# A change to a kernel

A Trainium2 kernel in raw Bass. Each change is traced through the code before it is run; then its result is given, and at the end why.

## The inputs

From the reference program:

~~~python
kernel_name = 'mk_adaln_ffn_d2_seqx_r4_7b47c7'
~~~

The reference program's inputs, by name, type and shape:

~~~text
x: float32 [16, 256, 256]
fside_16xSxS_0: float32 [16, 256, 256]
cond_64: float32 [16, 64]
mask_BxS_bk0: bool [16, 256]
L0_cond_g_in: float32 [256]
L0_cond_null_attn_bias: float32 [16]
L0_cond_Wq: float32 [256, 1024]
L0_cond_Wkv: float32 [256, 128]
L0_cond_Wo: float32 [1024, 256]
L0_cond_g_out: float32 [256]
L0_ffn_router_w: float32 [8, 256]
L0_ffn_W1: float32 [8, 256, 1024]
L0_ffn_b1: float32 [8, 1024]
L0_ffn_W2: float32 [8, 1024, 256]
L0_ffn_b2: float32 [8, 256]
L1_cond_wt: float32 [8, 256]
L1_cond_wg: float32 [8, 64]
L1_cond_w_gate: float32 [8, 256, 128]
L1_cond_w_up: float32 [8, 256, 128]
L1_cond_w_down: float32 [8, 128, 256]
L1_cond_sw_gate: float32 [256, 256]
L1_cond_sw_up: float32 [256, 256]
L1_cond_sw_down: float32 [256, 256]
L1_ffn_gate_w: float32 [8, 256]
L1_ffn_gate_b: float32 [8]
L1_ffn_expert_w: float32 [8, 256, 256]
L1_ffn_expert_b: float32 [8, 256]
~~~

## The kernel

This version passes the check below. Parts that the changes do not touch are left out, as marked.

~~~python
import numpy as np
def kernel_body(
    nc, x, side, cond_t, null_kv, mask, g_in, null_bias, wq, wkv, wo, router_t,
    w1, b1, w2, b2, wt_t, wg_t, moe_gate, moe_up, moe_down, sw_gate, sw_up, sw_down,
    gate_w_t, gate_b, expert_w_t, expert_b, g_out, out,
):
    from contextlib import ExitStack
    import concourse.bass as bass
    from concourse import mybir
    F32 = mybir.dt.float32
    BF16 = mybir.dt.bfloat16
    F16 = mybir.dt.float16
# ... lines 13 to 17 left out
    P = 128
    B, S, D = 16, 256, 256
    KD = D // P
    NB = S // P
    T = B * S
    NC = T // P
# ... lines 24 to 35 left out
    NF = FF // P
# ... lines 37 to 43 left out
    E1, M1 = 8, 128
# ... lines 45 to 47 left out
    TILES2 = -(-((2 * T + E1 * (P - 1)) // P) // RT) * RT
# ... lines 49 to 51 left out
    with ctx:
        def sb(name, shape, dt=F32):
            return ctx.enter_context(nc.sbuf_tensor(name, shape, dt))
        def sem(name):
            return ctx.enter_context(nc.semaphore(name))
        psum = ctx.enter_context(nc.psum_tensor("psum", [P, 8, 512], F32))
        bank = [psum[:, k, :] for k in range(8)]
        tokens = sb("tokens", [P, NC, D])
        big_w = sb("big_w", [P, E0 * KD * FF])
        arena = sb("arena", [P, 23216])
# ... lines 62 to 64 left out
            def take(self, *shape, rows=P):
                n = int(np.prod(shape))
                ap = self.base[0:rows, self.at:self.at + n]
                self.at += n
                assert self.at <= self.base.shape[1], self.at
                if len(shape) == 2:
                    ap = ap.rearrange("p (a b) -> p a b", b=shape[1])
                if len(shape) == 3:
                    ap = ap.rearrange("p (a b c) -> p a b c", b=shape[1], c=shape[2])
                return ap
        ident = sb("ident", [P, P])
        ones = sb("ones", [P, P])
        before = sb("before", [P, P])
# ... lines 78 to 93 left out
        router_g = sb("router_g", [P, KD, 32])
# ... lines 95 to 203 left out
        NTC = 8
# ... lines 205 to 284 left out
        V = Arena(big_w)
        mgu_s = V.take(KD, E1, 2 * M1)
        sg_s = V.take(KD, NSH * M1)
        su_s = V.take(KD, NSH * M1)
        md_s = V.take(E1 + NSH, D)
        wt_s = V.take(KD, E1)
        wg_s = V.take(E1, rows=64)
        cond_s = V.take(B, rows=64)
        cgo = V.take(B, E1)
        cg = V.take(B, E1)
        x2 = tokens
        NOH = 4
# ... lines 297 to 307 left out
        NU = NC // 2
        N = Arena(arena)
        p_s = N.take(NC, D)
        yg = [N.take(D) for _ in range(NU)]
# ... lines 312 to 322 left out
        c_y = [N.take(D) for _ in range(RT)]
        N.at = NC * D
        yk = [N.take(2 * NB, D) for _ in range(RT)]
        z_s = [N.take(NB, D) for _ in range(RT)]
        z_t = [N.take(KD, S) for _ in range(RT)]
        ge = [N.take(NB, D) for _ in range(2)]
        res = [N.take(NB, D) for _ in range(RT)]
        pooled = N.take(KD)
        flog = [N.take(E2) for _ in range(RT)]
        ftop = [N.take(8) for _ in range(RT)]
        fdiff = [N.take(1) for _ in range(RT)]
        gsort = [N.take(2) for _ in range(RT)]
        gb_half = N.take(E2)
        flogs = N.take(B, E2)
        gate = N.take(B, E2)
        flower = N.take(B, E2)
        feq1 = N.take(B, E2)
        feq2 = N.take(B, E2)
        fmax1 = N.take(B)
        fmax2 = N.take(B)
        fcnt1 = N.take(B)
        fcnt2 = N.take(B)
        fmany = N.take(1)
        Q = Arena(arena[:, E0 * NF * D:])
        glog = Q.take(NC, E1)
        gnm = Q.take(NC)
        gex = Q.take(NC, E1)
        gsum = Q.take(NC)
        ghit = Q.take(NC, E1)
        gtop = Q.take(NC)
        m1 = Q.take(NC)
        m2 = Q.take(NC)
        oh1 = Q.take(E1, NC)
        oh2 = Q.take(E1, NC)
        both = Q.take(E1, NC)
        seg2 = Q.take(E1, NC)
        run2 = Q.take(E1, NC)
        rank2 = Q.take(E1, NC)
        prod2 = Q.take(E1, NC)
        w_k = sb("w_k", [P, 2, NC])
        pos_k = Q.take(NC, 2)
        hi_k = Q.take(NC).bitcast(F16).rearrange("p (k c) -> p k c", k=2)
        lo_k = Q.take(NC).bitcast(F16).rearrange("p (k c) -> p k c", k=2)
        tok_h = Q.take(NC // 2).bitcast(F16)
        ntile2 = Q.take(E1)
        tcum2 = Q.take(E1)
# ... lines 369 to 374 stand in the diff
        token2_i = sb("token2_i", [P, NC], I32)
        pos_k_i = sb("pos_k_i", [P, NC, 2], I32)
        hi_k_i = Q.take(2 * NC).bitcast(I32).rearrange("p (c k) -> p c k", k=2)
        tile_e2, row_tok2 = tile_e, row_tok
        d_top = [sb(f"d_top{k}", [P, 8], mybir.dt.uint32) for k in range(RT)]
        many_i = sb("many_i", [P, 1], I32)
        h_dram = nc.dram_tensor("h_sorted_from", [T, D], F32, kind="Internal").ap()
        h_late = nc.dram_tensor("h_late", [1 + B * QL, D], F32, kind="Internal").ap()
        y_late = nc.dram_tensor("y_late", [TILES_L * P, D], F32, kind="Internal").ap()
        x1_dram = nc.dram_tensor("x1", [T, D], F32, kind="Internal").ap()
        z_kept = nc.dram_tensor("z_kept", [B, P, KD * S], F32, kind="Internal").ap()
        y2_dram = nc.dram_tensor("y2_sorted", [TILES2 * P, D], F32, kind="Internal").ap()
        y_dram = nc.dram_tensor("y_sorted", [TILES * P, D], F32, kind="Internal").ap()
        ld_x = [sem(f"ld_x{k}") for k in range(4)]
        ld_w = sem("ld_w")
        ld_bias = sem("ld_bias")
        ld_wo = sem("ld_wo")
        ld_mask = sem("ld_mask")
        ld_w1 = sem("ld_w1")
        ld_w2 = sem("ld_w2")
        ld_b = sem("ld_b")
        ld_v = sem("ld_v")
        const = sem("const")
        gconst = sem("gconst")
        early = sem("early")
        gsetup = sem("gsetup")
        gch0 = sem("gch0")
        slots = sem("slots")
        setup = sem("setup")
        xvar = sem("xvar")
        xsd = sem("xsd")
        xnorm = sem("xnorm")
        x_ps = sem("x_ps")
        x_ev = sem("x_ev")
        k_ps = sem("k_ps")
        k_ev = sem("k_ev")
        q_ps = sem("q_ps")
        q_ev = sem("q_ev")
        v_ps = sem("v_ps")
        v_ev = sem("v_ev")
        scores = sem("scores")
        simmed = sem("simmed")
        exped = sem("exped")
        recip = sem("recip")
        normed = sem("normed")
        turned = sem("turned")
        pt_ev = sem("pt_ev")
        pv = sem("pv")
        at_ev = sem("at_ev")
        last_ps = sem("last_ps")
        at_done = sem("at_done")
        o_ps = sem("o_ps")
        o_ev = sem("o_ev")
        dch = sem("dch")
        ovar = sem("ovar")
        osd = sem("osd")
        hnorm = sem("hnorm")
        h_ps = sem("h_ps")
        h_ev = sem("h_ev")
        h_st = [sem(f"h_st{k}") for k in range(4)]
        lg_ps = sem("lg_ps")
        lsub = sem("lsub")
        lexp = sem("lexp")
        cpart = sem("cpart")
        csum = sem("csum")
        tie_in = sem("tie_in")
        tie_ps = sem("tie_ps")
        onehot = sem("onehot")
        tab_ps = sem("tab_ps")
        tab_ps2 = sem("tab_ps2")
        onehot2 = sem("onehot2")
        table = sem("table")
        got = [sem(f"got{k}") for k in range(2)]
        g_ps = sem("g_ps")
        g_ev = sem("g_ev")
        up_ps = sem("up_ps")
        up_ev = sem("up_ev")
        t_ps = sem("t_ps")
        t_eva = sem("t_eva")
        t_evd = sem("t_evd")
        dn_ps = sem("dn_ps")
        dn_ev = sem("dn_ev")
        y_st = [sem(f"y_st{k}") for k in range(2)]
        cgc = sem("cgc")
        cg_ps = sem("cg_ps")
        a_add = sem("a_add")
        a_x1 = sem("a_x1")
        a_t = sem("a_t")
        a_tc = sem("a_tc")
        a_gu = sem("a_gu")
        a_lk = sem("a_lk")
# ... lines 466 to 471 stand in the diff
        tie_ps2 = sem("tie_ps2")
        c_g = sem("c_g")
        c_gc = sem("c_gc")
        c_up = sem("c_up")
        c_lk = sem("c_lk")
        c_lkd = sem("c_lkd")
        c_md = sem("c_md")
        c_mt = sem("c_mt")
        c_mtc = sem("c_mtc")
        c_dn = sem("c_dn")
        c_yc = sem("c_yc")
        d_z1 = sem("d_z1")
        d_z = sem("d_z")
        d_zt = sem("d_zt")
        d_ztc = sem("d_ztc")
        d_keep = [sem(f"d_keep{k}") for k in range(RT)]
        d_back = sem("d_back")
        d_log = sem("d_log")
        d_gt = sem("d_gt")
        d_lg = sem("d_lg")
        d_ch = sem("d_ch")
        d_sub = sem("d_sub")
        d_exp = sem("d_exp")
        d_ok = sem("d_ok")
        d_e = sem("d_e")
        d_ge = sem("d_ge")
        d_r1 = sem("d_r1")
        d_res = sem("d_res")
        d_all = sem("d_all")
        f_r = sem("f_r")
        ld_x2 = [sem(f"ld_x2{k}") for k in range(4)]
        a_got = [sem(f"a_got{k}") for k in range(4)]
        a_st = [sem(f"a_st{k}") for k in range(2)]
        c_got = [sem(f"c_got{k}") for k in range(3)]
        c_st = [sem(f"c_st{k}") for k in range(3)]
        d_got = [sem(f"d_got{k}") for k in range(3)]
        d_st = [sem(f"d_st{k}") for k in range(3)]
        held = sem("held")
        paced = sem("paced")
        rep_ok = sem("rep_ok")
        ld_vg = sem("ld_vg")
        l_sub, l_e, l_p, l_t, l_tc, l_pv = simmed, exped, normed, turned, pt_ev, pv
        l_ac, l_oc, l_ht, l_htc, l_lg, late_qk = at_ev, o_ev, h_ps, h_ev, lg_ps, scores
        l_hs, l_bp, l_pen, null_got = h_st
        lt_ps, lt_ev, l_in, l_out, l_rows, l_beat, l_won, l_rep = cpart, csum, tie_in, tie_ps, recip, at_done, last_ps, v_ps
# ... lines 517 to 541 left out
        def unit(v):
            c = 4 * v if v < NU // 2 else 4 * (v - NU // 2) + 1
            return slice(c, c + NB + 1, NB), (c, c + NB)
        NULL_UNITS = {11: (0, 1), 12: (2, 3), 13: (4, 5), 14: (6, 7)}
        UNIT_CHUNKS = [c for v in range(NU) for c in unit(v)[1]]
# ... lines 547 to 555 left out
        def _(sp):
# ... lines 557 to 561 left out
            def load_x():
                for u in range(4):
                    cs = slice(u * NC // 4, (u + 1) * NC // 4)
                    sp.dma_start(x2[:, cs, :], xr[:, cs, :]).then_inc(ld_x2[u], 16)
            def load_shared():
                for dst, src in (
                    (wt_s, wt_t.rearrange("(k p) e -> p k e", p=P)),
                    (sg_s, sw_gate.rearrange("(k p) m -> p k m", p=P)), (su_s, sw_up.rearrange("(k p) m -> p k m", p=P)),
                    (md_s[:, E1:, :], sw_down.rearrange("(k p) d -> p k d", p=P)),
# ... lines 571 to 632 left out
            def store_unit(v):
                sp.wait_ge(a_x1, 2 * v + 2)
                sp.dma_start(x1r[:, unit(v)[0], :], x2[:, unit(v)[0], :]).then_inc(a_st[v % 2], 16)
# ... lines 636 to 652 left out
            with sp.If(general):
                store_tiles(TILES, y_dram, False)
                for v in range(NU // 2):
# ... lines 656 to 659 left out
            for v in range(NU // 2, NU):
                store_unit(v)
            sp.dma_start(md_s[:, 0:E1, :], moe_down.rearrange("e m d -> m e d")).then_inc(ld_vg, 16)
            for k in range(KD):
                for half, src in enumerate((moe_gate, moe_up)):
                    sp.dma_start(mgu_s[:, k, :, half * M1:(half + 1) * M1], src[:, k, :].rearrange("p (e m) -> p e m", e=E1)
# ... lines 666 to 697 left out
        def _(pool):
            pool.memset(ident[:, :], 0.0).then_inc(const, 1)
# ... lines 700 to 703 left out
            pool.memset(router_g[:, :, :], 0.0).then_inc(const, 1)
# ... lines 705 to 707 left out
            pool.affine_select(out=ident[:, :], in_=ident[:, :], compare_op=ALU.not_equal, fill=1.0, base=0,
# ... lines 709 to 725 left out
            with pool.If(general):
# ... lines 727 to 736 left out
                for c0 in (1, W0 + 1 + P):
                    pool.affine_select(out=bias[:, :, c0:c0 + P], in_=bias[:, :, c0:c0 + P], compare_op=ALU.is_ge, fill=-BIG,
# ... lines 739 to 799 left out
            def expert_rows(rows, first):
                for i in range(first, NC):
                    c = UNIT_CHUNKS[i]
                    if i >= first + NU:
                        pool.wait_ge(a_x1, i - NU + 1)
                    gather_rows(yg[i % NU], rows, pos_i[:, c:c + 1], a_got[i % NU // 4])
                    if first:
                        space()
            with pool.If(general):
                expert_rows(y_dram, 0)
                pool.sem_inc(paced, NU)
            with pool.Else():
                expert_rows(y_late, NU)
# ... lines 813 to 841 left out
        def _(pe):
            pe.sem_inc(g_ps, 2)
            b_s, b_t, b_pv, b_a, b_b = bank[0:2], bank[2:4], bank[4:6], bank[6], bank[7]
            def project_x(b, first):
# ... lines 846 to 848 left out
                for k in range(KD):
                    for n in range(NB):
                        mm = pe.transpose(b_a[:, k * S + n * P:k * S + (n + 1) * P], xn[:, n, k * P:(k + 1) * P], ident[:, :])
# ... lines 852 to 883 left out
            def qk(b, s):
# ... lines 885 to 892 left out
                for c0, w, n in ((0, W0, 0), (W0, W1C, 1)):
                    mm = pe.matmul(bk[:, c0:c0 + w], q_t[half, s // 2, n * P:(n + 1) * P], k_t[half, 0:w],
                                   start=False, stop=n == NB - 1)
                mm.then_inc(scores, 1)
            def turn(b, s):
# ... lines 898 to 900 left out
                for n, c0 in enumerate((0, W0, W0 + P)):
                    mm = pe.transpose(bk[:, n * P:(n + 1) * P], pn[:, s % NPN, c0:c0 + P], ident[:, :])
# ... lines 903 to 946 left out
            def turn_late_x(c):
                pe.wait_ge(xnorm, c + 1)
                for k in range(KD):
                    mm = pe.transpose(bank[7][:, k * P:(k + 1) * P], xn_l[:, k * P:(k + 1) * P], ident[:, :])
# ... lines 951 to 976 left out
            def turn_late(t):
                for j in range(NPAIR):
                    mm = pe.transpose(bank[4 - 2 * t + j // 4][0:LW, (j % 4) * P:(j % 4 + 1) * P], ex_l[t][:, j, :], ident[:, :])
# ... lines 980 to 1041 left out
            def late_rank_and_table():
                pe.wait_ge(l_in, 1)
                for c in range(NTW):
                    mm = pe.transpose(bank[c // 4][:, c % 4 * P:(c % 4 + 1) * P], key_l[:, c:c + 1].broadcast_to([P, P]), ident[:, :])
# ... lines 1046 to 1063 left out
            def numbers(cells, n):
                assert E0 == E1 == E2
# ... lines 1066 to 1068 left out
            def rows_in(i, u, turn_no):
                hold(pe, got[u], 16 * turn_no + 16)
                pe.wait_ge(g_ev, i)
                for k in range(KD):
                    mm = pe.transpose(bank[0][:, k * P:(k + 1) * P], gath[u][:, k * P:(k + 1) * P], ident[:, :])
# ... lines 1074 to 1083 left out
            def turn_up(j, u):
# ... lines 1085 to 1087 left out
                for f in range(NF):
                    mm = pe.transpose(bank[3 + f // 4][:, (f % 4) * P:(f % 4 + 1) * P], act1[u][:, f * P:(f + 1) * P], ident[:, :])
# ... lines 1090 to 1120 left out
            with pe.If(general):
# ... lines 1122 to 1135 left out
                with pe.Fori(0, NC // 4) as r:
                    for half in range(2):
                        for u in (2 * half, 2 * half + 1):
# ... lines 1139 to 1141 left out
                            for k in range(KD):
                                mm = pe.transpose(bank[u % 2][:, k * P:(k + 1) * P], h_n[u][:, k * P:(k + 1) * P], ident[:, :])
                            mm.then_inc(h_ps, 1)
                        for u in (2 * half, 2 * half + 1):
                            c = 4 * r + u
                            pe.wait_ge(h_ev, c + 1 + 2)
                            for k in range(KD):
                                mm = pe.matmul(bank[7][:, bass.ds(c * E0, E0)], h_t[u % 2][:, k, :], router_g[:, k, 0:E0],
# ... lines 1150 to 1153 left out
            with pe.Else():
                pe.wait_ge(setup, NSETUP)
                pe.wait_ge(gsetup, 5)
                turn_late_x(0)
                project_late_kv(0)
                project_late_q(0, True)
                attend_late(0, 0, True, False)
                pe.wait_ge(ld_wo, 16)
                with pe.Fori(0, (NTW - 2) // 2) as r:
                    for u in range(2):
                        attend_late(2 * r + u + 1, (u + 1) % 2, False, False)
                attend_late(NTW - 1, (NTW - 1) % 2, False, True)
                pe.wait_ge(l_tc, 2 * NTW)
                pe.wait_ge(l_ac, 2 * NTW - 1)
                weigh_late((NTW - 1) % 2, 1)
                project_late_o(bank[1], lambda j: at_null)
                pe.wait_ge(l_ac, 2 * NTW)
                project_late_o(bank[0], lambda j: at_l[:, j, :])
                for c in range(NTW + 1):
                    pe.wait_ge(hnorm, c + 1)
                    if c == 0:
                        pe.wait_ge(l_oc, NTW + 1)
                    for k in range(KD):
                        mm = pe.transpose(bank[c // 2][:, (c % 2 * KD + k) * P:(c % 2 * KD + k + 1) * P], h_l[:, c, k * P:(k + 1) * P],
                                          ident[:, :])
                    if c % 2 or c == NTW:
                        mm.then_inc(l_ht, 1)
                for g in range(NTW // 2):
                    pe.wait_ge(l_htc, g + 1)
                    for k in range(KD):
                        mm = pe.matmul(bank[6][32 * g:32 * g + 32, 0:2 * P], router_g[:, k, :], ht_l[:, 2 * g:2 * g + 2, k * P:(k + 1) * P],
                                       start=k == 0, stop=k == KD - 1)
                mm.then_inc(lt_ps, 1)
                pe.wait_ge(l_htc, NTW // 2 + 1)
                for k in range(KD):
                    pe.matmul(bank[7][:, 0:E0], ht_l[:, NTW, k * P:(k + 1) * P], router_g[:, k, 0:E0], start=k == 0, stop=k == KD - 1)
                pe.wait_ge(lt_ev, 1)
                for n in range(2):
                    mm = pe.transpose(bank[5][:, n * P:(n + 1) * P], lgt_s[:, n * P:(n + 1) * P], ident[:, :])
                mm.then_inc(l_lg, 1)
                late_rank_and_table()
                experts(TILES_L)
            def turn_x1(v):
                pe.wait_ge(a_x1, 2 * v + 2)
                if v >= 2:
                    pe.wait_ge(a_tc, v - 1)
                for k in range(KD):
# ... lines 1201 to 1214 stand in the diff
                for half, w in enumerate((sg_s, su_s)):
                    for k in range(KD):
                        mm = pe.matmul(bank[up_bank(b) + q][:, half * S:(half + 1) * S], w[:, k, q * M1:(q + 1) * M1],
                                       p_s[:, unit(b)[1][k], :], start=k == 0, stop=k == KD - 1)
                mm.then_inc(a_gu, 1)
            def shared_down(b, u):
                pe.wait_ge(a_md, 2 * b + 2)
                if not isinstance(b, int) or b > 0:
                    pe.wait_ge(a_dc, b)
                for n in range(NB):
                    for q in range(NSH):
                        mm = pe.matmul(bank[6][:, n * D:(n + 1) * D], mid[u][q][:, n * P:(n + 1) * P], md_s[:, E1 + q, :],
                                       start=q == 0, stop=q == NSH - 1)
                mm.then_inc(a_d, 1)
            def shared(b, alone=False):
                for q in range(NSH):
                    shared_up(b, q, b == 0)
                if not alone:
                    shared_down(b - 1, (b - 1) % 2)
            NT2 = 2 * NC // NTC
            def fill_table2(m):
                u = m % NOH
                pe.wait_ge(onehot2, m + 1)
                for c in range(NTC):
                    mm = pe.matmul(bank[3][:, 0:TILES2], oh_lo2[u][:, :, c], oh_hi2[u][:, :, c],
                                   start=isinstance(m, int) and m + c == 0, stop=isinstance(m, int) and m == NT2 - 1 and c == NTC - 1)
                mm.then_inc(tab_ps2, 1)
            def shared_part(v):
                if v < 4:
                    shared_up(v // 2, v % 2, v < 2)
                elif v % 3 == 1:
                    shared_down((v - 4) // 3, (v - 4) // 3 % 2)
                else:
                    shared_up((v + 2) // 3, (v + 1) % 3, False)
            pe.wait_ge(ld_v, 16 * NLD2)
            turn_x1(0)
# ... lines 1251 to 1262 stand in the diff
            pe.wait_ge(tie_in2, 1)
            flat = both.rearrange("p e c -> p (e c)")
            pe.matmul(bank[4][:, 0:cols], before[:, :], flat, start=True, stop=True)
            pe.matmul(bank[5][:, 0:cols], ones[:, :], flat, start=True, stop=True).then_inc(tie_ps2, 1)
            for b in range(SH_L + 2, SH_L + 4):
                shared(b)
            for m in range(NT2):
                fill_table2(m)
                if m == NT2 // 2 - 1:
                    shared(SH_L + 4)
            for b in range(SH_L + 5, SH_G):
                shared(b)
            shared_down(SH_G - 1, (SH_G - 1) % 2)
            def choice_in(i, u, turn_no):
                hold(pe, c_got[u], 16 * turn_no + 16)
                if not isinstance(i, int) or i > 0:
                    pe.wait_ge(c_gc, i)
                for k in range(KD):
                    mm = pe.transpose(bank[0][:, k * P:(k + 1) * P], c_gath[u][:, k * P:(k + 1) * P], ident[:, :])
                mm.then_inc(c_g, 1)
            def choice_up(i, u, e):
                pe.wait_ge(c_gc, i + 1)
                if not isinstance(i, int) or i >= RT:
                    pe.wait_ge(c_md, i - RT + 1)
                for k in range(KD):
                    mm = pe.matmul(bank[2 + u][:, 0:2 * M1], c_gt[u][:, k, :],
                                   mgu_s[:, k, bass.ds(e, 1), :].rearrange("p a m -> p (a m)"), start=k == 0, stop=k == KD - 1)
                mm.then_inc(c_up, 1)
            def choice_turn(i, u):
                pe.wait_ge(c_md, i + 1)
                if not isinstance(i, int) or i > 0:
                    pe.wait_ge(c_mtc, i)
                pe.transpose(bank[1][:, 0:M1], c_mid[u], ident[:, :]).then_inc(c_mt, 1)
            def choice_down(i, u, e):
                pe.wait_ge(c_mtc, i + 1)
                if not isinstance(i, int) or i > 0:
                    pe.wait_ge(c_yc, i)
                pe.matmul(bank[5][:, 0:D], c_midt[u], md_s[:, bass.ds(e, 1), :].rearrange("p a d -> p (a d)"),
                          start=True, stop=True).then_inc(c_dn, 1)
            def choice_step(i, u, turn_no, e_down, e_up):
                static = isinstance(i, int)
                down, up = not static or 4 <= i, not static or 1 <= i < TILES2 + 1
                if not static or i < TILES2:
                    choice_in(i, u, turn_no)
                if not static or 3 <= i < TILES2 + 3:
# ... lines 1308 to 1324 left out
            def turn_z(b, u):
# ... lines 1326 to 1328 left out
                for k in range(KD):
                    for n in range(NB):
                        mm = pe.transpose(bank[0][:, k * S + n * P:k * S + (n + 1) * P], z_s[u][:, n, k * P:(k + 1) * P], ident[:, :])
# ... lines 1332 to 1374 left out
            for s in range(SH_G, NU):
                shared(s, alone=s == SH_G)
            shared_down(NU - 1, (NU - 1) % 2)
# ... lines 1378 to 1400 left out
        def _(act):
            act.sem_inc(t_eva, 1)
            b_a, b_b = bank[6], bank[7]
            def copies(b):
                act.wait_ge(x_ps, b + 1)
                act.copy(xn_t[:, :, 1:1 + S], b_a.rearrange("p (k t) -> p k t", k=KD)).then_inc(x_ev, 1)
                act.wait_ge(k_ps, b + 1)
                act.copy(k_t[:, 1:1 + S], b_b[:, 0:S]).then_inc(k_ev, 1)
                for j in range(4):
                    act.wait_ge(q_ps, 4 * b + j + 1)
                    act.copy(q_t[:, 2 * j:2 * j + 2, :], (b_a, b_b)[j % 2].rearrange("p (a t) -> p a t", a=2)).then_inc(q_ev, 1)
            def attend(b, more):
                for s in range(H):
# ... lines 1414 to 1416 left out
                    for n, (c0, c1) in enumerate(((0, W0), (W0, SW))):
                        a = act.activation(pr[:, s % NPR, c0:c1], sim[:, s % NSIM, c0:c1], ACT.Exp,
# ... lines 1419 to 1424 left out
                act.copy(tokens[:, bass.ds(b * NB, NB), :], b_a.rearrange("p (n d) -> p n d", n=NB)).then_inc(o_ev, 1)
            def late_rows(c):
                act.wait_ge(x_ps, c + 1)
                act.copy(xt_l, bank[7][:, 0:D].rearrange("p (k t) -> p k t", k=KD)).then_inc(x_ev, 1)
            def late_keys_and_values(c, slot):
                act.wait_ge(k_ps, c + 1)
                act.copy(k_l[:, :, 0:QL], bank[7][:, 2 * P:3 * P].rearrange("p (t s) -> p t s", t=2)).then_inc(k_ev, 1)
                act.copy(v_l[0:QL, slot::2, :], bank[7][0:QL, 3 * P:4 * P].rearrange("p (t d) -> p t d", t=2)).then_inc(v_ev, 1)
            def attend_late(c, slot, first, last):
                if not last:
                    late_rows(c + 1)
                if not first:
                    act.wait_ge(l_pv, 2 * c)
                    act.copy(at_l[:, :, QL:P], bank[6].rearrange("p (j q) -> p j q", q=QL)).then_inc(l_ac, 1)
# ... lines 1439 to 1443 left out
                if not first:
                    act.wait_ge(o_ps, c)
                    act.copy(o_l[:, bass.ds(c - 1, 1), :].rearrange("p a d -> p (a d)"), bank[0][:, 0:D]).then_inc(l_oc, 1)
                if not last:
                    late_queries(c + 1)
                for t in range(2):
                    act.wait_ge(l_t, 2 * c + 1 + t)
                    act.copy(pt_l[t][0:LW, :].rearrange("p (a t) -> p a t", a=2), psum[0:LW, 4 - 2 * t:6 - 2 * t, :]).then_inc(l_tc, 1)
                act.wait_ge(l_pv, 2 * c + 1)
                act.copy(at_l[:, :, 0:QL], bank[6].rearrange("p (j q) -> p j q", q=QL)).then_inc(l_ac, 1)
            def late_queries(c):
                for n, a in enumerate((1, 0)):
                    act.wait_ge(q_ps, 2 * c + n + 1)
                    act.copy(q_l[:, 4 * a:4 * a + 4, :], bank[a].rearrange("p (j t) -> p j t", j=4)).then_inc(q_ev, 1)
            act.wait_ge(const, NCONST)
            general = branch(act)
            with act.If(general):
# ... lines 1461 to 1472 left out
                with act.Fori(0, NC // 4) as r:
                    for u in range(4):
# ... lines 1475 to 1477 left out
                        act.copy(h_t[u % 2], bank[u % 2][:, 0:D].rearrange("p (k t) -> p k t", k=KD)).then_inc(h_ev, 1)
                act.wait_ge(lsub, 1)
                act.activation(ex, ex, ACT.Exp).then_inc(lexp, 1)
            with act.Else():
# ... lines 1482 to 1492 left out
                act.copy(at_l[:, :, QL:P], bank[6].rearrange("p (j q) -> p j q", q=QL)).then_inc(l_ac, 1)
                act.wait_ge(o_ps, NTW)
                act.copy(o_l[:, NTW, :], bank[1][:, 0:D]).then_inc(l_oc, 1)
                act.wait_ge(o_ps, NTW + 1)
                act.copy(o_l[:, NTW - 1, :], bank[0][:, 0:D]).then_inc(l_oc, 1)
# ... lines 1498 to 1500 left out
                act.copy(iota_l, iota_f[:, :].unsqueeze(2).broadcast_to([P, P, NTW])).then_inc(l_rep, 1)
                for m in range((NTW + 2) // 2):
                    n = min(2, NTW + 1 - 2 * m)
                    act.wait_ge(l_ht, m + 1)
                    act.copy(ht_l[:, 2 * m:2 * m + n, :], bank[m][:, 0:n * D].rearrange("p (c d) -> p c d", c=n)).then_inc(l_htc, 1)
                act.wait_ge(lt_ps, 1)
                act.copy(lgt_s, bank[6][:, 0:2 * P]).then_inc(lt_ev, 1)
# ... lines 1508 to 1511 left out
            def up_copy(i, u):
                act.wait_ge(up_ps, i + 1)
                act.copy(act1[u].rearrange("p (a f) -> p a f", a=2), psum[:, 1:3, :]).then_inc(up_ev, 1)
            def relu_half(j):
                e = act.value_load(tile_e[0:1, bass.ds(j, 1)], min_val=0, max_val=E0 - 1)
                hold(act, t_ps, j + 1)
                for f in range(NF // 2):
                    a = act.activation(act_t[:, f, :], bank[3][:, f * P:(f + 1) * P], ACT.Relu,
                                       bias=b1_s[:, bass.ds(e * NF + f, 1)])
                a.then_inc(t_eva, 1)
            def experts(tiles):
                up_copy(0, 0)
                with act.Fori(0, (tiles - 1) // 2) as r:
                    for v in range(2):
                        relu_half(2 * r + v)
                        up_copy(1 + 2 * r + v, (1 + v) % 2)
                if tiles % 2 == 0:
                    relu_half(tiles - 2)
                    up_copy(tiles - 1, 1)
                relu_half(tiles - 1)
            with act.If(general):
                experts(TILES)
            with act.Else():
                experts(TILES_L)
            def copy_x1(v):
                act.wait_ge(a_t, v + 1)
                act.copy(p_s[:, unit(v)[0], :], bank[3 * (v % 2)].rearrange("p (k t) -> p k t", k=KD)).then_inc(a_tc, 1)
            def copy_shared(b):
                act.wait_ge(a_d, b + 1)
                act.copy(p_s[:, unit(b)[0], :], bank[6].rearrange("p (n d) -> p n d", n=NB)).then_inc(a_dc, 1)
            def copy_up(b, q):
                if b > 0:
                    act.wait_ge(a_md, 2 * b - 1 + q)
                hold(act, a_gu, 2 * b + q + 1)
                up = bank[up_bank(b) + q]
                act.activation(leak[q], up[:, 0:S], ACT.Relu, scale=-0.01).then_inc(a_lk, 1)
                act.activation(gu[q][:, 0:S], up[:, 0:S], ACT.Relu).then_inc(a_lk, 1)
                act.copy(gu[q][:, S:], up[:, S:]).then_inc(a_lk, 1)
            def shared(b, alone=False):
                for q in range(NSH):
                    copy_up(b, q)
                if not alone:
                    copy_shared(b - 1)
            def shared_part(v):
                if v < 4:
                    copy_up(v // 2, v % 2)
                elif v % 3 == 1:
# ... lines 1559 to 1568 stand in the diff
            act.wait_ge(lsub, 2)
            act.activation(gex, gex, ACT.Exp, scale=0.5).then_inc(lexp, 1)
            for b in range(SH_L, SH_G):
                shared(b)
            copy_shared(SH_G - 1)
            def choice_step(i, u, turn_no):
                static = isinstance(i, int)
                if not static or i < TILES2:
                    act.wait_ge(c_g, i + 1)
                    act.copy(c_gt[u], bank[0][:, 0:D].rearrange("p (k t) -> p k t", k=KD)).then_inc(c_gc, 1)
                if not static or 4 <= i:
                    w = (u - 4) % RT
                    if not static or i - 4 >= RT:
                        hold(act, c_st[w], 16 * (turn_no - (2 if u == 0 else 1)))
                    hold(act, c_dn, i - 3)
                    act.copy(c_y[w], bank[5][:, 0:D]).then_inc(c_yc, 1)
                if not static or 1 <= i < TILES2 + 1:
                    v = (u - 1) % RT
                    act.wait_ge(c_up, i)
                    act.copy(c_leak[v], bank[2 + v][:, 0:M1]).then_inc(c_lk, 1)
            for i in range(3 * RT):
                choice_step(i, i % RT, i // RT)
            with act.Fori(3, TILES2 // RT) as r:
                for u in range(RT):
                    choice_step(RT * r + u, u, r)
            for i in range(TILES2, TILES2 + 4):
                choice_step(i, i % RT, i // RT)
            def copy_z(b, u, turn_no):
                if not isinstance(b, int) or b >= RT:
                    hold(act, d_keep[u], 16 * turn_no)
                act.wait_ge(d_zt, b + 1)
                for k in range(KD):
                    act.activation(z_t[u][:, k, :], bank[0][:, k * S:(k + 1) * S], ACT.Copy,
                                   accum_out=pooled[:, k:k + 1]).then_inc(d_ztc, 1)
            def gates(b, u):
                act.wait_ge(d_sub, b + 1)
                act.activation(fdiff[u], ftop[u][:, 1:2], ACT.Tanh, bias=ftop[u][:, 0:1], scale=-1.0)
                act.copy(flogs[:, bass.ds(b, 1), :].rearrange("p a e -> p (a e)"), flog[u]).then_inc(d_exp, 1)
            def gelu(b, c):
                act.wait_ge(d_e, 2 * b + c + 1)
                if not isinstance(b, int) or b > 0:
                    act.wait_ge(d_r1 if c == 0 else d_res, b)
                act.activation(ge[c].rearrange("p n d -> p (n d)"), bank[2 + c], ACT.Gelu).then_inc(d_ge, 1)
            def gated_step(b, u, turn_no):
                static = isinstance(b, int)
                if not static or 1 <= b < B + 1:
# ... lines 1615 to 1620 left out
            for s in range(SH_G, NU):
                shared(s, alone=s == SH_G)
            copy_shared(NU - 1)
# ... lines 1624 to 1643 left out
        def _(dve):
# ... lines 1645 to 1652 left out
            def scale_weights():
# ... lines 1654 to 1657 left out
                for k in range(KD):
# ... lines 1659 to 1663 left out
                    dve.tensor_scalar(router_g[:, k, 0:E0], router[:, k, :], gout[:, k:k + 1], None, ALU.mult).then_inc(setup, 1)
            def general_setup():
# ... lines 1666 to 1677 left out
                for c0 in (0, W0):
                    dve.tensor_copy(bias[:, :, c0], nb_bc[:, :]).then_inc(gsetup, 1)
# ... lines 1680 to 1698 left out
            def biased(b, s):
# ... lines 1700 to 1702 left out
                for n, (c0, c1) in enumerate(((0, W0), (W0, SW))):
                    i = dve.tensor_tensor_reduce(sim[:, s % NSIM, c0:c1], b_s[s % 2][:, c0:c1], bias[:, s, c0:c1], -1.0, 3e38,
# ... lines 1705 to 1820 left out
            def link(ins):
                steps[0] += 1
                ins.then_inc(dch, 1)
                dve.wait_ge(dch, steps[0])
# ... lines 1825 to 1828 left out
            def general_routing():
# ... lines 1830 to 1847 left out
                def search():
# ... lines 1849 to 1851 left out
                    def step(r):
# ... lines 1853 to 1857 left out
                        unit = units[:, bass.ds(r, 1), :].rearrange("p a e -> p (a e)")
# ... lines 1859 to 1864 left out
                        chain(dve.scalar_tensor_tensor(raised_f, bank[6][:, 0:NCAND * E0], float(CAPACITY), unit, ALU.is_ge, ALU.mult))
# ... lines 1866 to 2116 left out
                dve.wait_ge(y_st[0], 16 * ((tiles + 1) // 2) + 16)
            general = branch(dve)
            with dve.If(general):
                dve.sem_inc(simmed, S_FREE)
                dve.sem_inc(pt_ev, T_FREE)
                dve.sem_inc(at_ev, PV_FREE)
                general_setup()
                normalise_x(0, True)
                copy_v(0)
                with dve.Fori(0, B - 1) as b:
                    attend(b, True)
                attend(B - 1, False)
                dve.wait_ge(o_ev, B + 1)
                for c in range(NC):
                    i = dve.bn_stats(xstat[:, c, :], tokens[:, c, :])
                i.then_inc(gch0, 1)
                dve.wait_ge(gch0, 3)
                for c in range(NC):
                    i = dve.bn_aggr(omv[:, c, :], xstat[:, c, :])
                i.then_inc(ovar, 1)
                dve.wait_ge(osd, 1)
                dve.reciprocal(r_rstd, r_rstd).then_inc(gch0, 1)
                dve.wait_ge(gch0, 4)
                dve.wait_ge(o_ev, B + 1)
                with dve.Fori(0, NC // 4) as r:
                    for u in range(4):
                        c = 4 * r + u
                        dve.wait_ge(h_ps, c + 1)
                        dve.wait_ge(h_st[u], 16 * r + 16)
                        dve.tensor_scalar(h_n[u], tokens[:, bass.ds(c, 1), :].rearrange("p a d -> p (a d)"),
                                          omv[:, bass.ds(c, 1), 0], r_rstd[:, bass.ds(c, 1)], ALU.subtract, ALU.mult).then_inc(hnorm, 1)
                dve.wait_ge(lg_ps, NC + 2)
                dve.tensor_copy(lg, bank[7][:, 0:NC * E0].rearrange("p (c e) -> p c e", e=E0)).then_inc(gch0, 1)
                dve.wait_ge(gch0, 5)
                general_routing()
                all_steps = steps[0]
                experts(TILES, False)
            with dve.Else():
                steps[0] = 0
                late_attention()
                late_routing()
                assert steps[0] <= all_steps
                dve.sem_inc(dch, all_steps - steps[0])
                steps[0] = all_steps
                experts(TILES_L, True)
# ... lines 2162 to 2167 stand in the diff
            def add_rows(i, first):
                c = UNIT_CHUNKS[i]
                if i % 4 == 0:
                    dve.wait_ge(a_got[i % NU // 4], 64 * ((i - first) // NU + 1))
                dve.tensor_tensor(x2[:, c, :], x2[:, c, :], yg[i % NU], ALU.add).then_inc(a_x1, 1)
            def rows_and_products(first):
                for b in range(SH_X):
                    shared_products(dve, b, b % 2)
                    for i in range(NU + 4 * b, NU + 4 * b + 4):
                        add_rows(i, first)
            with dve.If(general):
                for u in range(4):
                    dve.wait_ge(ld_x2[u], 16)
                for i in range(NU):
                    add_rows(i, 0)
                place_weights()
                rows_and_products(0)
# ... lines 2185 to 2196 stand in the diff
            dve.memset(seg2, 1.0)
            dve.wait_ge(lexp, 2)
            link(dve.tensor_reduce(gsum, gex, AXX, ALU.add))
            link(dve.memset(seg2[:, :, 0:1], 0.0))
            link(dve.reciprocal(gsum, gsum))
            link(dve.tensor_tensor(glog, gex, gsum.unsqueeze(2).broadcast_to(bc), ALU.mult))
            rev_c = rev8[:, :].unsqueeze(1).broadcast_to(bc)
            rev_e = rev8[:, :].unsqueeze(2).broadcast_to(bt)
            for m, oh_k in ((m1, oh1), (m2, oh2)):
                link(dve.tensor_reduce(m, glog, AXX, ALU.max))
                link(dve.tensor_tensor(ghit, glog, m.unsqueeze(2).broadcast_to(bc), ALU.is_equal))
                link(dve.tensor_tensor(ghit, ghit, rev_c, ALU.mult))
                link(dve.tensor_reduce(gtop, ghit, AXX, ALU.max))
                link(dve.tensor_tensor(oh_k, gtop.unsqueeze(1).broadcast_to(bt), rev_e, ALU.is_equal))
                if m is m1:
                    link(dve.scalar_tensor_tensor(glog, oh1.rearrange("p e c -> p c e"), -4.0, glog, ALU.mult, ALU.add))
            link(dve.tensor_tensor(both, oh1, oh2, ALU.add))
            dve.sem_inc(tie_in2, 1)
            link(dve.scalar_tensor_tensor(gsum, m1, 1e-20, m2, ALU.add, ALU.add))
            link(dve.reciprocal(gsum, gsum))
            for k, m in enumerate((m1, m2)):
                link(dve.tensor_tensor(w_k[:, k, :], m, gsum, ALU.mult))
            dve.wait_ge(tie_ps2, 1)
            w = E1 * NC
            link(dve.tensor_tensor_scan(flat(run2), flat(seg2), bank[5][:, 0:w], 0.0, ALU.mult, ALU.add))
            link(dve.tensor_tensor(flat(rank2), flat(run2), bank[5][:, 0:w], ALU.subtract))
            link(dve.tensor_tensor(flat(rank2), flat(rank2), bank[4][:, 0:w], ALU.add))
            link(dve.tensor_scalar(cnt_i[:, :], run2[:, :, NC - 1], float(P - 1), None, ALU.add))
            link(dve.tensor_scalar(cnt_i[:, :], cnt_i[:, :], 7, None, ALU.logical_shift_right))
            link(dve.tensor_copy(ntile2, cnt_i[:, :]))
            link(dve.tensor_tensor_scan(tcum2, ones[:, 0:E1], ntile2, 0.0, ALU.mult, ALU.add))
            link(dve.tensor_tensor(tstart2, tcum2, ntile2, ALU.subtract))
            link(dve.scalar_tensor_tensor(rank2, tstart2.unsqueeze(2).broadcast_to(bt), float(P), rank2, ALU.mult, ALU.add))
            for k, oh_k in enumerate((oh1, oh2)):
                link(dve.tensor_tensor(prod2, rank2, oh_k, ALU.mult))
                link(dve.tensor_reduce(pos_k[:, :, k], prod2.rearrange("p e c -> p c e"), AXX, ALU.add))
            link(dve.tensor_copy(pos_k_i[:, :, :], pos_k))
            link(dve.tensor_scalar(hi_k_i[:, :, :], pos_k_i[:, :, :], 7, None, ALU.logical_shift_right))
            link(dve.tensor_copy(hi_k, hi_k_i.rearrange("p c k -> p k c")))
            link(dve.scalar_tensor_tensor(lo_k, hi_k, -float(P), pos_k.rearrange("p c k -> p k c"), ALU.mult, ALU.add))
            bx = [P, TILES2, E1 - 1]
            link(dve.tensor_tensor(tcmp2, iota_f[:, 0:TILES2].unsqueeze(2).broadcast_to(bx),
                                   tstart2[:, 1:E1].unsqueeze(1).broadcast_to(bx), ALU.is_ge))
            link(dve.tensor_reduce(tile_f2, tcmp2, AXX, ALU.add))
            link(dve.tensor_copy(tile_e2[:, :], tile_f2))
            NT2 = 2 * NC // NTC
            dve.wait_ge(rep_ok, 1)
            for m in range(NT2):
                if m >= NOH:
                    dve.wait_ge(tab_ps2, m - NOH + 1)
                k, c0, lo2, hi2 = m % 2, (m // 2) * NTC, oh_lo2[m % NOH], oh_hi2[m % NOH]
                cs = slice(c0, c0 + NTC)
                bl, bh = [P, P, NTC], [P, TILES2, NTC]
                dve.tensor_tensor(lo2, iota_rep, lo_k[:, k, cs].unsqueeze(1).broadcast_to(bl), ALU.is_equal)
                if m:
                    dve.wait_ge(onehot2, m)
                link(dve.tensor_tensor(oh_eq2, iota_rep[:, 0:TILES2, :], hi_k[:, k, cs].unsqueeze(1).broadcast_to(bh), ALU.is_equal))
                dve.tensor_tensor(hi2, oh_eq2, tok_h[:, cs].unsqueeze(1).broadcast_to(bh), ALU.mult).then_inc(onehot2, 1)
# ... lines 2255 to 2287 left out
            def sum_choices(b, u, turn_no):
# ... lines 2289 to 2291 left out
                if isinstance(b, int):
                    hold(dve, a_dc, NU // 2 + 1 + b // 2)
                for k in range(2):
                    if k:
                        hold(dve, d_z1, b + 1)
                    for n in range(NB):
                        base = z_s[u][:, n, :] if k else p_s[:, bass.ds(b * NB + n, 1), :].rearrange("p a d -> p (a d)")
# ... lines 2299 to 2359 left out
            for s in range(SH_G, NU):
                shared_products(dve, s, s % 2)
                if s == NU - 2:
# ... lines 2363 to 2366 left out
            dve.wait_ge(a_dc, NU)
# ... lines 2368 to 2441 left out
~~~

## The check

Each version is built for the chip and then run in the instruction-level simulator with its race detector on. The run must end, and the outputs must be finite and agree with the reference within bounds. A version can fail by a data race, a semaphore race, a deadlock, NaN or inf, wrong values, a read of memory that it has not written, or a refusal by the build. The simulator fills memory that was never written with NaN and refuses most reads of bytes that still belong to an earlier tile.

## Change 1, to the kernel above

~~~diff
--- before.py
+++ after.py
@@ -369,6 +369,9 @@
         tstart2 = Q.take(E1)
         tcmp2 = Q.take(TILES2, E1 - 1)
         tile_f2 = Q.take(TILES2)
+        NLB = NU // 4
+        lgt_2 = Q.take(S)
+        wt_g = router_g
         leak = [Q.take(S) for _ in range(NSH)]
         gu = [Q.take(2 * S) for _ in range(NSH)]
         mid = [[Q.take(S) for _ in range(NSH)] for _ in range(2)]
@@ -466,6 +469,8 @@
         a_lkd = sem("a_lkd")
         a_md = sem("a_md")
         a_lg = sem("a_lg")
+        a_lc = sem("a_lc")
+        a_lt = sem("a_lt")
         a_d = sem("a_d")
         a_dc = sem("a_dc")
         tie_in2 = sem("tie_in2")
@@ -1201,14 +1206,22 @@
                     for n, c in enumerate(unit(v)[1]):
                         mm = pe.transpose(bank[3 * (v % 2)][:, k * S + n * P:k * S + (n + 1) * P], x2[:, c, k * P:(k + 1) * P], ident[:, :])
                 mm.then_inc(a_t, 1)
-            def choice_logits(v):
-                pe.wait_ge(a_tc, v + 1)
-                cs = unit(v)[1]
-                for n in range(NB):
-                    for k in range(KD):
-                        mm = pe.matmul(bank[7][:, cs[n] * E1:(cs[n] + 1) * E1], p_s[:, cs[k], n * P:(n + 1) * P], wt_s[:, k, :],
+            def choice_logits(m):
+                pe.wait_ge(a_tc, 4 * m + 4)
+                pe.wait_ge(cgc, 1)
+                if m:
+                    pe.wait_ge(a_lc, m)
+                for k in range(KD):
+                    for g in range(4):
+                        mm = pe.matmul(bank[7][32 * g:32 * g + 32, 0:S], wt_g[:, k, :], p_s[:, unit(4 * m + g)[1][k], :],
                                        start=k == 0, stop=k == KD - 1)
                 mm.then_inc(a_lg, 1)
+            def turn_logits(m):
+                pe.wait_ge(a_lc, m + 1)
+                for n in range(NB):
+                    c0 = n * S + m % 2 * P
+                    mm = pe.transpose(bank[4 + m // 2][:, c0:c0 + P], lgt_2[:, n * P:(n + 1) * P], ident[:, :])
+                mm.then_inc(a_lt, 1)
             def shared_up(b, q, first):
                 if not first:
                     pe.wait_ge(a_lk, 3 * (2 * b - 1 + q))
@@ -1251,12 +1264,17 @@
             for v in range(NU):
                 if v + 1 < NU:
                     turn_x1(v + 1)
-                choice_logits(v)
+                if v % 4 == 3:
+                    choice_logits(v // 4)
+                if v == NU - 1:
+                    turn_logits(v // 4)
                 if v == 0:
                     pe.wait_ge(cgc, 1)
                     pe.matmul(bank[6][:, 0:B * E1], ones[0:64, :], cgo[0:64].rearrange("p b e -> p (b e)"),
                               start=True, stop=True).then_inc(cg_ps, 1)
                 shared_part(v)
+                if v % 4 == 0 and v:
+                    turn_logits(v // 4 - 1)
             shared_down(SH_L - 2, (SH_L - 2) % 2)
             for b in range(SH_L, SH_L + 2):
                 shared(b)
@@ -1559,10 +1577,15 @@
                     copy_shared((v - 4) // 3)
                 else:
                     copy_up((v + 2) // 3, (v + 1) % 3)
+            def copy_logits(m):
+                act.wait_ge(a_lg, m + 1)
+                act.copy(lgt_2, bank[7][:, 0:S]).then_inc(a_lc, 1)
             copy_x1(0)
             for v in range(NU):
                 if v + 1 < NU:
                     copy_x1(v + 1)
+                if v % 4 == 3:
+                    copy_logits(v // 4)
                 shared_part(v)
             copy_shared(SH_L - 2)
             act.copy(iota_rep, iota_f[:, :].unsqueeze(2).broadcast_to([P, P, NTC])).then_inc(rep_ok, 1)
@@ -2162,6 +2185,7 @@
             def place_weights():
                 dve.wait_ge(ld_v, 16 * NLD2)
                 bo = [64, B, E1]
+                dve.tensor_copy(wt_g[:, :, 0:E1], wt_s)
                 dve.tensor_tensor(cgo[0:64], cond_s.unsqueeze(2).broadcast_to(bo), wg_s.unsqueeze(1).broadcast_to(bo), ALU.mult).then_inc(cgc, 1)
                 dve.wait_ge(cg_ps, 1)
                 dve.tensor_copy(cg.rearrange("p b e -> p (b e)"), bank[6][:, 0:B * E1]).then_inc(cgc, 1)
@@ -2185,12 +2209,13 @@
             with dve.Else():
                 place_weights()
                 rows_and_products(NU)
-            dve.wait_ge(a_lg, B)
             dve.wait_ge(cgc, 2)
-            b4 = [P, B, NB, E1]
-            link(dve.tensor_tensor(glog.rearrange("p (b n) e -> p b n e", b=B),
-                                   bank[7][:, 0:NC * E1].rearrange("p (b n e) -> p b n e", b=B, n=NB),
-                                   cg.unsqueeze(2).broadcast_to(b4), ALU.add))
+            for t in range(NB):
+                dve.wait_ge(a_lt, 2 * t + 2)
+                g = dve.tensor_tensor(glog.rearrange("p (q n t) e -> p t n q e", n=2, t=NB)[:, t, :, :, :],
+                                      bank[4 + t].rearrange("p (n q x) -> p n q x", n=2, x=32)[:, :, :, 0:E1],
+                                      cg.rearrange("p (q n) e -> p n q e", n=2), ALU.add)
+            link(g)
             link(dve.tensor_reduce(gnm, glog, AXX, ALU.max))
             dve.tensor_tensor(gex, glog, gnm.unsqueeze(2).broadcast_to(bc), ALU.subtract).then_inc(lsub, 1)
             dve.tensor_scalar(tok_h, token2_i[:, :], float(-T // 2), None, ALU.add)
~~~

### Trace

1. Hunks in order.
 - Arena: `NLB`, `lgt_2 = Q.take(S)` (256 floats per partition) ahead of `leak`, `gu`, `mid`, `hi_k_i`; `wt_g = router_g`.
 - Semaphores `a_lc`, `a_lt`.
 - PE functions: `choice_logits(m)` per four units into bank 7, 32 partitions per unit; `turn_logits(m)` from `lgt_2` into bank 4 or 5.
 - PE loop: logits at v = 3, 7, 11, 15; turns at the end of v = 4, 8, 12 and inside v = 15.
 - ACT: `copy_logits`, bank 7 to `lgt_2`.
 - DVE: `wt_s` copied into `wt_g[:, :, 0:E1]`; two adds from banks 4 and 5 into `glog` replace one from bank 7, and `a_lt` replaces the wait on `a_lg`.

2. Space. FF's line is left out; eight slices fit banks 3 and 4 in `turn_up`, so Q starts at 8·8·256 = 16384 if NF is 8, leaving 6832 floats.
 - Ten 256s give 2560 and five 32s give 160. The small ones from `pos_k` to `tstart2` give 168, so 2888.
 - 2T + 1016 = 9208, over 128 is 71; with RT = 3, TILES2 = 72. `tcmp2` is 504 and `tile_f2` 72, so 3464.
 - `lgt_2` takes it to 3720, `leak` 512, `gu` 1024, `mid` 1024 to 6280, `hi_k_i` 64 to 6344. That is below 6832 by 488 floats, so `take`'s assertion holds under those values.

3. Do the shifted buffers hit the late N buffers? N restarts at 8192; `yk` to `res` end at 16896, and `pooled` to `fmany` add under 900, ending below 17800, Q offset 1416. `lgt_2` starts at offset 3464. They stay apart. The bytes of `lgt_2` were formerly `leak[0]`, written by ACT earlier still in the same phase.

4. Who writes `wt_g`? Pool does `pool.memset(router_g[:, :, :], 0.0)` and DVE fills only `0:E0`, with E0 = E1 = 8 by the assertion in `numbers`. Columns 8 to 31 stay zero, so no unwritten bytes feed the matmul. The new copy follows `dve.wait_ge(ld_v, 16 * NLD2)`, so `wt_s` has landed.
 - Does it overwrite router weights still in use? In the general branch DVE passed `dve.wait_ge(lg_ps, NC + 2)`. In the late branch the last read of `router_g` precedes the transposes that increment `l_lg`, whose logits late routing must consume; that DVE wait is left out. The subsequent PE expert work and DVE's expert results also lie between. PE matmuls complete in program order according to the Trainium skill's TensorE page.
 - RAW: the copy has no increment; the following `cgo` op increments `cgc`. The copy precedes it in the strict FIFO, on one datapath with a pipe drain after every op; the passing `bn_stats` runs and `lo2`/`hi2` pair publish several DVE writes by the last one's increment. PE waits `cgc` ≥ 1.

5. Bank 7 accumulation. Is k outside g harmful, since four groups are open at once in one bank? For k = 0 the four starts write partitions 0–31, 32–63, 64–95 and 96–127. The Trainium skill's PSUM page says a first matmul clears bits only in the bank × quadrants it writes, and that groups in different quadrants are independent. So k = 1 adds onto its own group's sum. Operands are [128, 32] and [128, 256], output [32, 256] at an allowed column tile.

6. Does `p_s` survive until the later read? `choice_logits(0)` at v = 3 reads units 0–3. `copy_shared(0)` first replaces unit 0 after `a_d` ≥ 1, from `shared_down(0)` at v = 4, later on PE. Copies 1, 2, 3 come at v = 7, 10, 13; units 1–3 were read at v = 3. Unit 4 is replaced after the loop and was read at v = 7. Its readiness is `a_tc` ≥ 4m + 4; for m = 3, ACT copied unit 15 at v = 14. Both sides hold.

7. `lgt_2` and bank 7 reuse.
 - PE's `choice_logits(m)` waits `a_lc` ≥ m before overwriting bank 7.
 - ACT's copy m+1 waits `a_lg` ≥ m+2, issued on PE at v = 4m+7, after `turn_logits(m)` at v = 4m+4. For m = 2 these are v = 15 and 12. In-order PE completion closes the write-after-read.
 - `turn_logits(m)` waits `a_lc` ≥ m+1, closing the read-after-write.

8. Banks 4 and 5. `turn_x1` uses 0 and 3, `shared_down` 6. `up_bank` is left out. The two-deep wait `3 * (2 * b - 1 + q)` needs only two banks, and for b = 8 and 9 the up matmuls run while banks 4 and 5 hold the tie results, without a visible guard. That excludes 4 and 5 there for both parities; for b = 0 to 5 the printed lines do not settle it, but nothing shows a collision. The expert readers of banks 4 and 5 are behind DVE's `cgc`, which PE waits for at v = 0.
 - DVE reads bank 4 after `a_lt` ≥ 2, when m = 0, 1 are complete; PE then writes only bank 5 of the two. Bank 5 is read after `a_lt` ≥ 4.
 - The tie matmuls overwrite both only after `tie_in2`, incremented after DVE's linked chain.

9. Deadlock at the end. DVE waits `a_lt` ≥ 4, thus ACT's copy 3 at v = 15, after `copy_up(5, 0)` at v = 14. That waits `a_md` ≥ 2·5−1 = 9. DVE's printed products for the SH_X loop cover b = 0–3 (16 rows, four per trip), giving 8. Can product 4 arrive while DVE waits?
 - Formerly `a_lg` = 16 needed ACT only up to `copy_x1(15)`, before that wait, so the new order does lengthen the chain.
 - The old code sheds light: before DVE can pass `tie_ps2`, PE runs `shared(7)`, including `shared_down(6)` with `a_md` ≥ 14. DVE's printed code between has no products, so another engine produces b = 4–6; `shared_products` takes the engine as argument. ACT also needed `a_md` ≥ 9 before its `lexp` increment, so that producer cannot wait for anything DVE does after `lexp`.
 - The producer's own lines are left out. Its inputs, `copy_up(4, 0)` and a free `mid[0]` after `shared_down(2)` at v = 10, come before v = 15. No printed cycle remains.

10. Other trips. At v = 7 PE needs `a_x1` ≥ 18, given by product 0 then rows 16, 17. At v = 11 it needs 26, after product 2, whose ups ran at v = 5, 6. At v = 13 it needs 30, after product 3, from ups at 8, 9. `copy_logits(1)` at ACT's v = 7 waits only for PE's v = 7, which needs `a_tc` ≥ 8 from ACT's v = 6. No cycle.

11. Index check. Output column is n·256 + (m%2)·128 + 32g + e in bank 4 + m//2. With q = 4(m%2) + g and t = m//2, the unit is 8t + q and its chunk 4q + 2n + t. `glog` splits as `(q n t)`, the same number. Batch is chunk // 2 = 2q + n, matching `cg` as `(q n)`. Example: m = 2, g = 1, n = 1 is unit 9, chunk 7, batch 3; q = 1, n = 1, t = 1 gives 7 and 3.
 - Each operand has three free dimensions: n, q, e. Only one input lies in PSUM, legal for VectorE.

12. Link count. One link replaces one link, so `dch` numbering is unchanged; the second add's increment follows the first on DVE's FIFO, and `gnm` waits for it.

13. Forecast. The riskiest new access is the four interleaved accumulations in bank 7, closed by `bank[7][32 * g:32 * g + 32, 0:S]` keeping one quadrant each. The remaining doubts are `up_bank` and the unseen producer of product 4, and the surrounding waits argue for both. A pass is expected.

Verdict before the run: it passes the check (chance of passing: 80 in 100).

### Result

The version failed with a data race.

~~~text
RaceCondition: Single-core race (core 0)
READ(arena) without proper synchronization with prior op WRITE(arena) which is Activation instruction #189, but this READ is only synchronized with Activation instructions through #188.
Prior Instruction I-7160 : ACT TensorCopy wait:S[a_t]>=1 out=[dt.float32@arena_set:[[23216, 128], [512, 2], [1, 256]]] in=[dt.float32@psum_set:[[4096, 128], [1, 512]]]  update:S[a_tc]++1
[cut]
~~~

## Trying a fix

The cut message places an `arena` read after the write by ACT #189, with the reader ordered only through #188. #189 waits `a_t` >= 1, writes two 256-float chunks 512 apart and increments `a_tc`: it is `copy_x1(0)` filling unit 0 of `p_s`. At PE's v = 0, `turn_x1(1)` has no `a_tc` wait, since its guard is `v >= 2`. Then `shared_part(0)` calls `shared_up(0, 0, True)`, which reads unit 0 and skips its only wait. The removed call `choice_logits(0)` had supplied `a_tc` >= 1; the new one starts at v = 3. The repair must restore that wait before `shared_part(0)`. Other first uses are covered: `turn_x1(2)` waits for 1 at v = 1, `turn_x1(3)` for 2 before unit 1, `turn_x1(6)` for 5 before unit 2, and later units likewise. So one wait in the v = 0 block suffices.

~~~diff
--- before.py
+++ after.py
@@ -1270,4 +1270,5 @@
                     turn_logits(v // 4)
                 if v == 0:
+                    pe.wait_ge(a_tc, 1)
                     pe.wait_ge(cgc, 1)
                     pe.matmul(bank[6][:, 0:B * E1], ones[0:64, :], cgo[0:64].rearrange("p b e -> p (b e)"),
~~~

The wait orders unit 0's first matmuls after #189. It cannot close a cycle: `copy_x1(0)` needs only `a_t` = 1 from `turn_x1(0)`, already issued on PE, and the original loop waited at the same point. No space or link count changes. The remaining risk is a second fault hidden so far, in the left-out expert buffers, `up_bank` or the producer of product 4; the printed waits make that less likely. Chance of passing: 82 in 100.

The patched version passed the check.

The run confirms that the one wait closes the reported race and that no second fault of the checked kinds was hidden behind it on the paths that these inputs take; the patched version was not run on a chip. The patch cures the fault: the wait stands where the old loop also waited for `a_tc` >= 1, so it gives up no overlap that the old loop had and no part of the change. The printed guards show no other unit of `p_s` that lacks the wait.

## Why change 1 failed

The deciding rule is the code's semaphore graph: a read on PE of what ACT wrote needs a wait on PE that covers the write. The Trainium skill's architecture page says engines run in parallel and synchronize only through semaphores, so on a chip PE could read `p_s` before the copy lands; not run.

Before the change, `pe.wait_ge(a_tc, v + 1)` at the head of the old `choice_logits(v)` ordered not only the logits but also the `shared_part(v)` that followed it on the same queue.

The trace in hindsight. The place missed is `shared_up` at v = 0. Step 8 quoted its wait `3 * (2 * b - 1 + q)` only to count banks, and step 6 checked `a_tc` for `choice_logits` alone, not for the other reader of `p_s`. Steps 9 and 10 ran the trips for deadlock, not for this read. Step 13 therefore named the wrong remaining doubts: `up_bank` and the producer of product 4 are unchanged in the patched version, which passed.

Three printed lines showed it: `if v >= 2:` in `turn_x1`, `if not first:` in `shared_up`, and `if v % 4 == 3:` around the logits.

Step 4 also leaned on the pipe drain to publish the `wt_g` copy through the next op's increment. The Trainium skill's VectorE page calls that drain no data-visibility fence, and similar pairs in passing code prove nothing about the chip. The message does not name that copy, and the patched version passed with it unchanged.

To carry over. When a per-trip step is batched to every fourth trip, list the waits it carried and check each later reader on the same queue, starting with trip 0, where guards such as `if not first` and `if v >= 2` are skipped.
